# Audio tower: convolution, relative-bias attention, and a quantised gated feed-forward

A Trainium2 kernel in raw Bass, and a series of changes to it. Each change is traced through the code, then its result is given.

Each engine has its own instruction queue and walks the same steps b, with steps 2 to 11 inside `Fori` loops; every stage in `PE_ORDER`, `DVE_ORDER` and `ACT_ORDER` carries an offset, so a step works on several of the 16 blocks at once. PSUM banks 0 to 3 rotate among the score pieces `P1` and `P2`, banks `OB` and `OB + 1` take the `PV` products, and banks `MB` and `MB + 1` are shared by the stages listed in the two `MISC` rings. The Sync queue stacks the split queries and keys into `qS` and `kS`, adds the negated row maximum `mneg` as an extra row, loads `x` and spills `hall`. The queues are ordered against each other by counting semaphores: a stage waits until the producer's count covers its block and until the last reader of the buffer it overwrites has counted. After the block loop a second part runs the quantised gated feed-forward.

## The inputs

The reference program's inputs, by name, type and shape:

~~~text
x: float32 [16, 256, 128]
L0_tok_W: float32 [256, 640]
L0_tok_b: float32 [256]
L0_tok_gamma: float32 [256]
L0_tok_beta: float32 [256]
L0_tok_running_mean: float32 [256]
L0_tok_running_var: float32 [256]
L0_attn_Wq: float32 [256, 256]
L0_attn_Wk: float32 [256, 256]
L0_attn_Wv: float32 [256, 256]
L0_attn_Wo: float32 [256, 256]
L0_attn_bo: float32 [256]
L0_attn_rel_emb: float32 [32, 16]
L0_ffn_w_gate: float32 [768, 256]
L0_ffn_w_up: float32 [768, 256]
L0_ffn_w_down: float32 [256, 768]
~~~

## The kernel

This version passes the check below. Parts that the changes do not touch are left out, as marked.

~~~python
import itertools
import math
from contextlib import ExitStack
import numpy as np
import concourse.bass as bass
from concourse import mybir
F32, F16, BF16 = mybir.dt.float32, mybir.dt.float16, mybir.dt.bfloat16
I16, U16, I32 = mybir.dt.int16, mybir.dt.uint16, mybir.dt.int32
ALU = mybir.AluOpType
ACT = mybir.ActivationFunctionType
X = mybir.AxisListType.X
ABSMAX = bass.bass_isa.ReduceOp.absmax
B, T, D = 16, 256, 128
CTX = 5
N = T - CTX + 1
TT = N // 2
C = 256
H, DH = 16, 16
KT = C // 128
NP = 256
G = 4
INNER, MT = 768, 6
BUCKETS, MAXDIST = 32, 128
LINE = TT - 1 + N
MASKED = -3.0e38
EPS = 1e-5
QMAX, WQMAX, BLOCK = 32767.0, 7.0, 32
FLOOR = 1e-12
CH, UW = 8, 3 * 2 * N
P1_ROWS, P2_ROWS = 65, 66
TWO_ONES = float(np.ones(2, np.float16).view(np.float32)[0])
W_CONV, W_Q, W_K, W_V, W_O, W_GATE, W_UP, W_DOWN = range(8)
def bucket_onehot():
    n = np.arange(-(TT - 1), N)
    large = BUCKETS // 2 + (np.log(np.maximum(n, 1) / (BUCKETS // 2)) / math.log(MAXDIST / (BUCKETS // 2))
                            * (BUCKETS - BUCKETS // 2)).astype(np.int64)
    bucket = np.where(n < BUCKETS // 2, n, np.minimum(large, BUCKETS - 1))
    hot = ((np.arange(BUCKETS)[:, None] == bucket[None, :]) & (n >= 0)[None, :]).astype(np.float32)
    return np.concatenate([hot, hot[:, ::-1]], axis=1)
def diagonals():
    eye, anti = np.eye(128, dtype=np.float32), np.zeros((128, TT), np.float32)
    anti[:TT] = np.eye(TT, dtype=np.float32)[::-1]
    return np.concatenate([eye, anti], axis=1)
def audio_tower(nc, x, cw, cb, gamma, beta, rmean, rvar, wq, wk, wv, wo, bo, rel, wg, wu, wd, hot, eyes, out):
    with ExitStack() as ctx:
        def sb(name, shape, dt=F32, scope=None):
            return (scope or ctx).enter_context(nc.sbuf_tensor(name, shape, dt))
        def sem(name):
            return ctx.enter_context(nc.semaphore(name))
        ps = ctx.enter_context(nc.psum_tensor("ps", [128, 8, 512], F32))
        line_t = nc.dram_tensor("line_t", (H, LINE), F32)
        line_n = nc.dram_tensor("line_n", (H, LINE), BF16)
        res = nc.dram_tensor("res", (B, TT, 2 * C), F32)
        up_raw = nc.dram_tensor("up_raw", (CH, 2, 128, UW), F32)
# ... lines 55 to 72 left out
        S = {n: sem(n) for n in names}
        def wait(eng, name, count):
            if isinstance(count, int) and count <= 0:
                return
            eng.wait_ge(S[name], count)
        def from_zero(eng, end, body):
            body(0)
            with eng.Fori(1, end) as i:
                body(i)
        def unregistered(eng, b):
            if not isinstance(b, int):
                eng.wait_ge(S["ident"], 2)
        def valued(eng, count):
            return count if isinstance(count, int) else eng.compute_val(count)
        pa = ctx.enter_context(ExitStack())
        def sba(name, shape, dt=F32):
            return sb(name, shape, dt, pa)
# ... lines 90 to 107 left out
        FF, NB = MT * C, MT * C // BLOCK
# ... lines 109 to 135 left out
        LATE = 4 * 2 * C
# ... lines 137 to 150 left out
        def bcast(v):
            return bass.AP(v.tensor, v.offset, [[0, 128], [1, C]])
        def ff_view(i):
            return ff_n[i].rearrange("p (m c) -> p m c", m=MT if i < 2 else 2)
# ... lines 155 to 168 left out
        def bank_dst(group, part):
            n = len(group)
            _, w, k, m, _ = group[0]
            cols = w.shape[3]
            flat = w[:, part, :, :].rearrange("p k c -> p (k c)")
            at = k * cols + m * 128
            return flat[:, at:at + n * 128], n
        def heads(km, i):
            if i < 2:
                return sq_n[:, i, km // 2, :].rearrange("p (s m r) -> p m r s", s=8, m=2)[:, km % 2]
            return sq_n[:, i, km // 2, km % 2 * 128:km % 2 * 128 + 128]
        def square(w, part, km, i):
            cols = w[:, part, km // 2, km % 2 * 128:km % 2 * 128 + 128]
            return cols.rearrange("p (r s) -> p r s", s=8) if i < 2 else cols
        def spread(pe, first, end, bank, at):
            pe.wait_ge(S["wamax"], end)
            for i in range(first, end):
                last = nc.tensor.transpose(ps[:, bank, at + (i - first) * 128:at + (i - first + 1) * 128],
                                           wam[:, i:i + 1].broadcast_to([128, 128]), identf[:])
            last.then_inc(S["wspread"], 1)
# ... lines 189 to 205 left out
            def step(ins):
                ins.then_inc(S["cbx_r"], 1)
                pool.wait_ge(S["cbx_r"], next(done))
# ... lines 209 to 218 left out
        CBX = 2 + 1 + 3 * 3 - 1
# ... lines 220 to 244 left out
        LO_CONV = len(banks)
        LO_Q, LO_K, LO_V, LO_O = (LO_CONV + 4 * (i + 1) for i in range(4))
# ... lines 247 to 269 left out
        def dve_first(dve):
# ... lines 271 to 278 left out
            for t in (qh, ql, kh, kl):
                nc.vector.memset(t[:, :, N:NP], 0.0).then_inc(S["dve_init"], 1)
            nc.vector.memset(mneg[:, N:NP], 0.0).then_inc(S["dve_init"], 1)
            dve.wait_ge(S["lines_ps"], 2)
            nc.vector.tensor_copy(lt_s[:, TT - 1:LINE], ps[0:H, 0, TT - 1:LINE]).then_inc(S["lines_sb"], 1)
# ... lines 284 to 312 left out
            nc.vector.tensor_copy(qks[:, 1:2], wscale[:, W_K:W_K + 1]).then_inc(S["dve_init"], 1)
            for t in va:
                nc.vector.memset(t[:, :, :, DH:32], 1.0).then_inc(S["dve_init"], 1)
            lo_of(dve, len(banks))
# ... lines 317 to 334 left out
                nc.tensor.matmul(ps[0:H, i, 0:LINE], rel_s, hot_s[:, i * LINE:(i + 1) * LINE],
                                 start=True, stop=True).then_inc(S["lines_ps"], 1)
            pe.wait_ge(S["ident"], 16)
            pe.wait_ge(S["cw_in"], 16)
            for j, group in enumerate(banks):
                for n, g in enumerate(group):
                    last = nc.tensor.transpose(ps[:, 2 + j, n * 128:(n + 1) * 128], g[0], identf[:])
                last.then_inc(S["wT_ps"], 1)
            pe_step(pe, -3, 1)
            spread(pe, 0, 1, 4, 256)
            pe.wait_ge(S["vec_ready"], 2)
            pe.wait_ge(S["lines_sb"], 4)
            for k in range(KT):
                last = nc.tensor.transpose(ps[:, 0, k * 128:(k + 1) * 128], var[:, k:k + 1].broadcast_to([128, 128]),
                                           identf[:])
            last.then_inc(S["rstd_ps"], 1)
            spread(pe, 1, 5, 5, 0)
        OB, MB = 4, 6
        def pieces(kind, off, first, end):
            return [(kind, off, n) for n in range(first, end)]
        P2, P1 = pieces("P2", 0, 0, 12), pieces("P1", 1, 0, 12)
        PE_ORDER = [("mT", 0, 0), ("q", 1, 0), ("q", 1, 1), ("k", 1, 0), ("k", 1, 1)] + P2[0:4] + [
                    ("conv", 2, 0), P2[4], ("conv", 2, 1), ("x2T", -1, 0), P2[5], ("conv", 2, 2), P2[6], ("PV", 0, 0),
                    ("conv", 2, 3), P2[7], ("conv", 2, 4), P2[8], ("conv", 2, 5), P2[9], ("PV", 0, 1), P2[10], P2[11],
                    ("v", 1, 0), P1[0], ("v", 1, 1), P1[1], ("PV", 0, 2), P1[2], P1[3], ("xT", 3, 0), P1[4],
                    ("PV", 0, 3), P1[5], P1[6], ("OT0", 0, 0), ("OT1", 0, 0), P1[7], P1[8], ("onT", 0, 0), P1[9],
                    P1[10], ("xnT", 2, 0), P1[11], ("wo", 0, 0), ("wo", 0, 1)]
        DVE_ORDER = [("h2", -1), ("stats2", -1), ("ql", 1), ("kl", 1), ("ax", -2)] + P2 + P1[0:4] + [
                     ("stats", 2), P1[4], ("xl", 3), P1[5], ("on", 0, 0), P1[6], ("on", 0, 1), P1[7], P1[8], P1[9],
                     ("onl", 0), P1[10], P1[11], ("xnl", 2)]
        ACT_ORDER = [("mneg", 0), ("qh", 1), ("kh", 1), ("xn2", -1)] + P2[0:3] + [("x2", -1)] + P2[3:7] + [
                     ("osb", 0, 0)] + P2[7:10] + [("relu", 2)] + P2[10:12] + [
                     ("osb", 0, 1), ("va", 1), ("osb", 0, 2), ("xh", 3), ("osb", 0, 3), ("xn", 2), ("onh", 0),
                     ("xnh", 2)]
        FF_BANKS = len(ff_banks)
        FF_BANK = [0, 1, 2]
        FF_DVE = {(-2, ("stats", 2)): [("wlo", 0, 2)], (-1, P1[2]): [("wlo", 0, 3)],
                  (B - 1, P2[11]): [("ffabs", 0)], (B - 1, ("on", 0, 1)): [("ffint", 0)],
                  (B - 1, ("onl", 0)): [("ffval", 0), ("ffpow", 0)],
                  (B, ("stats2", -1)): [("fflo", 0, j) for j in range(FF_BANKS)], (B, ("ax", -2)): [("ax", -1)]}
        FF_ACT = {(-2, ("relu", 2)): [("whi", 0, 2)], (-1, ("relu", 2)): [("whi", 0, 3)],
                  (-1, ("va", 1)): [("flipT", 0, i) for i in range(4)],
                  (-1, ("xh", 3)): [("flipT", 0, i) for i in range(4, 8)],
                  (B - 1, ("onh", 0)): [("ffhi", 0, j) for j in range(FF_BANKS)]}
        FF_PE = {(B - 1, ("onT", 0, 0)): [("ffspread", 0, 0)],
                 (B - 1, ("wo", 0, 1)): [("ffT", 0, j) for j in range(FF_BANKS)]}
        for i in range(8):
            FF_PE[-1, P1[i]] = [("flip", 0, i)]
        ORDERS = {"pe": (PE_ORDER, FF_PE), "dve": (DVE_ORDER, FF_DVE), "act": (ACT_ORDER, FF_ACT)}
        def step_order(engine, b):
            order, extra = ORDERS[engine]
            if not isinstance(b, int):
                return order
            todo = []
            for st in order:
                if runs(b, st[1]):
                    todo += [st] + extra.get((b, st), [])
            return todo
        MISC = [[("q", "ql_r", 1, 1, 1), ("conv", "relu_r", 1, 1, 2), ("xnT", "xnl_r", 1, 1, 2)],
                [("mT", "mneg_r", 1, 1, 0), ("k", "kl_r", 1, 1, 1), ("x2T", "x2_r", 1, 1, -1), ("v", "va_r", 1, 1, 1),
                 ("xT", "xl_r", 1, 1, 3), ("OT0", "on_r", 2, 1, 0), ("onT", "onl_r", 1, 1, 0)]]
        misc_at = {m[0]: (r, i) for r, ring in enumerate(MISC) for i, m in enumerate(ring)}
        misc_bank = {name: MB + r for name, (r, i) in misc_at.items()}
        misc_bank |= {"OT1": OB + 1, "wo": OB}
        PIECES = [st for st in PE_ORDER if st[0] in ("P1", "P2")]
        score_bank = {(kind, n): i % 4 for i, (kind, off, n) in enumerate(PIECES)}
        def runs(b, off):
            return not isinstance(b, int) or 0 <= b + off < B
        def misc_free(pe, stage, b):
            if stage not in misc_at:
                return
            r, i = misc_at[stage]
            i -= 1
            for back in range(5):
                while i >= 0:
                    _, name, per, n, off = MISC[r][i]
                    if runs(b - back if isinstance(b, int) else b, off):
                        return wait(pe, name, per * (b - back + off) + n)
                    i -= 1
                i += len(MISC[r])
        def score_free(pe, st, b):
            i = PIECES.index(st) - 4
            for back in range(5):
                while i >= 0:
                    kind, off, n = PIECES[i]
                    if runs(b - back if isinstance(b, int) else b, off):
                        return wait(pe, "sb_r" if kind == "P2" else "mx_r", 12 * (b - back + off) + n + 1)
                    i -= 4
                i += len(PIECES)
        def piece_heads(n):
            g, j = n // 3, n % 3
            if j == 2:
                return range(4 * g, 4 * g + 4), TT
            return range(4 * g + 2 * j, 4 * g + 2 * j + 2), N
        def three(out_ap, pairs):
            todo = []
            for (ah, al), (bh, bl) in pairs:
                todo += [(ah, bh), (al, bh), (ah, bl)]
            for i, (a, w) in enumerate(todo):
                last = nc.tensor.matmul(out_ap, a, w, start=(i == 0), stop=(i == len(todo) - 1))
            return last
        def pe_step(pe, b, par):
            odd = 1 - par
            for st in step_order("pe", b):
                name, off = st[0], st[1]
                part = st[2] if len(st) > 2 else 0
                c = b + off
                if name in misc_bank:
                    bank = ps[:, misc_bank[name], :]
                if name == "ffT":
                    wait(pe, "wdq_w", 1)
                    wait(pe, "sb_r", 12 * B)
                    for n, g in enumerate(ff_banks[part]):
                        last = nc.tensor.transpose(ps[:, FF_BANK[part], n * 128:(n + 1) * 128], g[0], identf[:])
                    last.then_inc(S["ffT_ps"], 1)
                elif name == "ffspread":
                    wait(pe, "sb_r", 12 * B)
                    spread(pe, 5, 6, 3, 0)
# ... lines 453 to 463 left out
                elif name == "conv":
                    if part == 0:
                        if isinstance(c, int) and c == 0:
                            wait(pe, "wT_lo", LO_CONV)
                        wait(pe, "xh_r", c + 1)
                        wait(pe, "xl_r", c + 1)
                        misc_free(pe, name, b)
                    t = part // 3
# ... lines 472 to 493 left out
                elif name in ("q", "k"):
# ... lines 495 to 503 left out
                    todo += [(w[:, 0, k, cols], xnl[:, k]) for k in range(KT)]
                    todo += [(w[:, 1, k, cols], xnh[:, k]) for k in range(KT)]
                    for i, (a, v) in enumerate(todo):
                        last = nc.tensor.matmul(bank[:, part * N:(part + 1) * N], a, v, start=(i == 0),
# ... lines 508 to 510 left out
                elif name == "v":
# ... lines 512 to 516 left out
                    last = three(bank[0:TT, part * C:(part + 1) * C],
                                 [((xnh[:, k, rows], xnl[:, k, rows]), (wvT[:, 0, k], wvT[:, 1, k]))
                                  for k in range(KT)])
                    if part == 1:
                        last.then_inc(S["v_ps"], 1)
                elif name == "P1":
                    if part == 0:
                        if isinstance(c, int) and c == 0:
# ... lines 525 to 533 left out
                    for n, hd in enumerate(heads):
                        last = nc.tensor.matmul(dst[:, n * w:(n + 1) * w], qS[odd][0:P1_ROWS, hd, qt],
                                                kS[odd][0:P1_ROWS, hd, 0:w], start=False, stop=True,
                                                skip_group_check=True)
                    last.then_inc(S["p1_ps"], 1)
                elif name == "mT":
                    wait(pe, "mx_r", 12 * (c + 1))
                    misc_free(pe, name, b)
                    for t in range(2):
                        last = nc.tensor.matmul(bank[0:H, t * TT:(t + 1) * TT], mx[0:TT, t, :], identf[0:TT, 0:TT],
                                                start=True, stop=True)
                    last.then_inc(S["mT_ps"], 1)
                elif name == "P2":
                    if part == 0:
                        wait(pe, "mneg_in", 16 * (c + 1))
                    score_free(pe, st, b)
                    heads, w = piece_heads(part)
                    kt = slice(TT, N) if w == TT else slice(0, TT)
                    for n, hd in enumerate(heads):
                        last = nc.tensor.matmul(ps[0:TT, score_bank[name, part], n * w:(n + 1) * w],
                                                kS[par][0:P2_ROWS, hd, kt], qS[par][0:P2_ROWS, hd, N - w:N],
                                                start=True, stop=True)
                    last.then_inc(S["p2_ps"], 1)
                elif name == "PV":
                    g, vc = part, va[odd if off else par]
                    wait(pe, "exp_r", 12 * c + 3 * (g + 1))
                    wait(pe, "va_r", c + 1)
                    wait(pe, "osb_r", 4 * c + g - 1)
                    if g == 0:
                        wait(pe, "h2_r", c)
                    elif g == 1:
                        wait(pe, "on_r", 2 * c)
                    p = pt[0:TT, g % 2]
                    for i in range(4):
                        nc.tensor.matmul(ps[32 * i:32 * i + 32, OB + g % 2, 0:N], vc[0:TT, 0, 4 * g + i, :],
                                         p[:, i // 2, (i % 2) * N:(i % 2) * N + N], start=True, stop=True,
                                         skip_group_check=True)
                    for i in range(4):
                        last = nc.tensor.matmul(ps[32 * i:32 * i + 32, OB + g % 2, TT:N],
                                                vc[0:TT, 1, 4 * g + i, :], p[:, 2, i * TT:(i + 1) * TT],
                                                start=False, stop=True, skip_group_check=True)
                    last.then_inc(S["pv_ps"], 1)
                elif name in ("OT0", "OT1"):
                    t = int(name[2])
                    wait(pe, "osb_r", 4 * (c + 1))
                    misc_free(pe, name, b)
                    for g in range(G):
                        last = nc.tensor.transpose(bank[0:TT, g * 128:(g + 1) * 128],
                                                   osb[:, g, t * TT:(t + 1) * TT], identf[:])
                    last.then_inc(S["oT_ps"], 1)
                elif name == "onT":
                    wait(pe, "on_r", 2 * (c + 1))
                    misc_free(pe, name, b)
                    for k in range(KT):
                        for t in range(2):
                            last = nc.tensor.transpose(bank[:, k * N + t * TT:k * N + (t + 1) * TT],
                                                       on[0:TT, t, k * 128:(k + 1) * 128], identf[0:TT, 0:TT])
                    last.then_inc(S["onT_ps"], 1)
                elif name == "wo":
                    if part == 0:
                        if isinstance(c, int) and c == 0:
                            wait(pe, "wT_lo", LO_O)
                        wait(pe, "onh_r", c + 1)
                        wait(pe, "onl_r", c + 1)
                        misc_free(pe, name, b)
                    rows = slice(part * TT, (part + 1) * TT)
                    last = three(bank[0:TT, part * C:(part + 1) * C],
                                 [((onh[:, k, rows], onl[:, k, rows]), (woT[:, 0, k], woT[:, 1, k]))
                                  for k in range(KT)])
                    if part == 1:
                        last.then_inc(S["wo_ps"], 1)
                elif name == "x2T":
                    wait(pe, "xn2_r", 2 * (c + 1))
                    misc_free(pe, name, b)
                    for k in range(KT):
                        for t in range(2):
                            last = nc.tensor.transpose(bank[:, k * N + t * TT:k * N + (t + 1) * TT],
                                                       xn2[0:TT, t, k * 128:(k + 1) * 128], identf[0:TT, 0:TT])
                    last.then_inc(S["x2T_ps"], 1)
        def misc(stage):
            return ps[:, misc_bank[stage], :]
        def whole(ap):
            return ap[:].rearrange("p k n -> p (k n)")
        def hall_of(c):
            return hall[0:TT, c, :] if isinstance(c, int) else hall[0:TT, bass.ds(c, 1), :].rearrange("p a n -> p (a n)")
        def x2t_of(c):
            return x2t[:, c] if isinstance(c, int) else x2t[:, bass.ds(c, 1)].rearrange("p a k n -> p (a k) n")
# ... lines 621 to 630 left out
        def ff_integers(dve, i):
            v, vi = (t[i].rearrange("p (a b) -> p a b", b=BLOCK) for t in (ff_n, ff_i))
            dve.wait_ge(S["wdq_s"], 2 * i + 2)
            nc.vector.tensor_tensor(vi, v, ff_r[i].unsqueeze(2).broadcast_to([128, NB, BLOCK]), ALU.mult
                                    ).then_inc(S["wdq_i"], 1)
        def ff_values(dve, i):
            v, vi = (t[i].rearrange("p (a b) -> p a b", b=BLOCK) for t in (ff_n, ff_i))
            dve.wait_ge(S["wdq_i"], i + 1)
            nc.vector.tensor_tensor(v, vi, ff_s[i].unsqueeze(2).broadcast_to([128, NB, BLOCK]), ALU.mult
                                    ).then_inc(S["wdq_w"], 1)
        def dve_step(dve, b, par):
            for st in step_order("dve", b):
                name, off = st[0], st[1]
# ... lines 644 to 679 left out
                elif name == "xl":
                    wait(dve, "xh_r", c + 1)
                    wait(dve, "conv_ps", c)
                    nc.vector.tensor_tensor(xl[:], misc("xT")[:, 0:T], xh[:], ALU.subtract).then_inc(S["xl_r"], 1)
                elif name in ("stats", "stats2"):
                    if name == "stats":
# ... lines 686 to 710 left out
                elif name == "on":
# ... lines 712 to 717 left out
                    nc.vector.tensor_tensor(on[0:TT, t].rearrange("p (h e) -> p h e", e=DH), src[:, :, 0:DH],
                                            rc[0:TT, t].unsqueeze(2).broadcast_to([TT, H, DH]), ALU.mult
                                            ).then_inc(S["on_r"], 1)
                elif name == "onl":
                    wait(dve, "onh_r", c + 1)
                    wait(dve, "wo_ps", c)
                    nc.vector.tensor_tensor(whole(onl), misc("onT")[:, 0:2 * N], whole(onh), ALU.subtract
                                            ).then_inc(S["onl_r"], 1)
                elif name == "h2":
                    wait(dve, "wo_ps", c + 1)
                    wait(dve, "hb_r", c + 1)
                    nc.vector.scalar_tensor_tensor(hall_of(c), misc("wo")[0:TT], wscale[0:TT, W_O:W_O + 1], hall_of(c),
                                                   ALU.mult, ALU.add).then_inc(S["h2_r"], 1)
                elif name == "ax":
                    wait(dve, "x2_r", c + 1)
                    dst = amax_x[:, c:c + 1] if isinstance(c, int) else amax_x[:, bass.ds(c, 1)]
                    nc.vector.tensor_reduce(dst, x2t_of(c), mybir.AxisListType.XY, ALU.max, apply_absolute_value=True
                                            ).then_inc(S["ax_r"], 1)
        def act_step(act, b, par):
            odd = 1 - par
            for st in step_order("act", b):
# ... lines 739 to 754 left out
                elif name == "flipT":
                    i = st[2]
                    act.wait_ge(S["flipT_ps"], i + 1)
                    nc.scalar.activation(biasT[0:TT, 2 * i:2 * i + 2].rearrange("p h n -> p (h n)"),
                                         ps[0:TT, OB + i % 2, 0:2 * N], ACT.Copy).then_inc(S["biasT_r"], 1)
                elif name == "osb":
                    g = st[2]
                    wait(act, "pv_ps", 4 * c + g + 1)
                    if g == 0:
                        wait(act, "oT_ps", 2 * c)
                    nc.scalar.activation(osb[:, g], ps[:, OB + g % 2, 0:N], ACT.Copy).then_inc(S["osb_r"], 1)
                elif name == "xh":
                    wait(act, "xT_ps", c + 1)
                    wait(act, "conv_ps", c)
                    nc.scalar.activation(xh[:], misc("xT")[:, 0:T], ACT.Copy).then_inc(S["xh_r"], 1)
                elif name == "relu":
                    wait(act, "conv_ps", c + 1)
                    wait(act, "xn_r", 2 * c)
                    wait(act, "hb_r", c)
                    nc.scalar.activation(h[0:TT], misc("conv")[0:TT].rearrange("p (t c) -> p t c", t=2), ACT.Relu,
                                         scale=wscale[0:TT, 0:1]).then_inc(S["relu_r"], 1)
                elif name in ("xn", "xn2"):
                    if name == "xn":
                        src, dst, r, o, sfx, read = h, xn, rstd, nb, "", "xnT_ps"
                    else:
                        src, dst, r, o, sfx, read = (hall_of(c).rearrange("p (t c) -> p t c", t=2), xn2, rstd2, nb2, "2",
                                                     "x2T_ps")
                    wait(act, f"nb{sfx}_r", c + 1)
                    wait(act, read, c)
                    for t in range(2):
                        nc.scalar.activation(dst[0:TT, t], src[0:TT, t], ACT.Identity, bias=o[0:TT, t:t + 1],
                                             scale=r[0:TT, t:t + 1]).then_inc(S[f"xn{sfx}_r"], 1)
                elif name == "mneg":
                    wait(act, "mT_ps", c + 1)
                    wait(act, "mneg_in", 16 * c)
                    nc.scalar.activation(mneg[:, 0:N], misc("mT")[0:H, 0:N], ACT.Copy, scale=-1.0
                                         ).then_inc(S["mneg_r"], 1)
                elif name == "xnh":
                    wait(act, "xnT_ps", c + 1)
                    wait(act, "v_ps", c)
                    nc.scalar.activation(whole(xnh), misc("xnT")[:, 0:2 * N], ACT.Copy).then_inc(S["xnh_r"], 1)
                elif name in ("qh", "kh"):
                    hi, col = (qh, 0) if name == "qh" else (kh, 1)
                    if isinstance(c, int) and c == 0:
                        wait(act, "dve_init", INIT)
                    wait(act, name[0] + "_ps", c + 1)
                    wait(act, "stack_in", 96 * c)
                    nc.scalar.activation(hi[:, :, 0:N], misc(name[0])[:, 0:2 * N].rearrange("p (m n) -> p m n", m=2),
                                         ACT.Copy, scale=qks[:, col:col + 1]).then_inc(S[name + "_r"], 1)
                elif name == "va":
                    wait(act, "v_ps", c + 1)
                    wait(act, "pv_ps", 4 * (c - 1))
                    nc.scalar.activation(va[odd][0:TT, :, :, 0:DH],
                                         misc("v")[0:TT].rearrange("p (t h e) -> p t h e", t=2, h=H), ACT.Copy,
                                         scale=wscale[0:TT, W_V:W_V + 1]).then_inc(S["va_r"], 1)
                elif name == "onh":
                    wait(act, "onT_ps", c + 1)
                    wait(act, "wo_ps", c)
                    nc.scalar.activation(whole(onh), misc("onT")[:, 0:2 * N], ACT.Copy).then_inc(S["onh_r"], 1)
                elif name == "x2":
                    wait(act, "x2T_ps", c + 1)
                    nc.scalar.activation(x2t_of(c), misc("x2T")[:, 0:2 * N].rearrange("p (k n) -> p k n", k=KT),
                                         ACT.Copy).then_inc(S["x2_r"], 1)
        def pool_norm(pool, c, m, v, r, o, sfx):
            wait(pool, f"mv{sfx}_r", 2 * (c + 1))
            wait(pool, f"xn{sfx}_r", 2 * c)
            nc.gpsimd.tensor_tensor(v[0:TT], m[0:TT, :, 1], epsc[0:TT], ALU.add).then_inc(S[f"ve{sfx}_r"], 1)
            nc.gpsimd.tensor_tensor(o[0:TT], m[0:TT, :, 0], minus[0:TT], ALU.mult).then_inc(S[f"nm{sfx}_r"], 1)
            wait(pool, f"ve{sfx}_r", c + 1)
            nc.gpsimd.tensor_tensor(r[0:TT], v[0:TT], nhalf[0:TT], ALU.pow).then_inc(S[f"rstd{sfx}_r"], 1)
            wait(pool, f"rstd{sfx}_r", c + 1)
            wait(pool, f"nm{sfx}_r", c + 1)
            nc.gpsimd.tensor_tensor(o[0:TT], o[0:TT], r[0:TT], ALU.mult).then_inc(S[f"nb{sfx}_r"], 1)
        def pool_step(pool, b, par):
            if runs(b, -1):
                pool_norm(pool, b - 1, mv2, ve2, rstd2, nb2, "2")
            if runs(b, 2):
                c = b + 2
                wait(pool, "relu_r", c + 1)
                nc.gpsimd.tensor_tensor(h[0:TT], h[0:TT], bc[0:TT, 1:2, :].broadcast_to([TT, 2, C]), ALU.mult
                                        ).then_inc(S["v1_r"], 1)
                wait(pool, "v1_r", c + 1)
                nc.gpsimd.tensor_tensor(h[0:TT], h[0:TT], bc[0:TT, 2:3, :].broadcast_to([TT, 2, C]), ALU.add
                                        ).then_inc(S["h_r"], 1)
            if runs(b, 2):
                pool_norm(pool, c, mv, ve, rstd, nb, "")
                wait(pool, "h_r", c + 1)
                hc = hall_of(c).rearrange("p (t c) -> p t c", t=2)
                nc.gpsimd.tensor_tensor(hc, h[0:TT], bc[0:TT, 3:4, :].broadcast_to([TT, 2, C]), ALU.add
                                        ).then_inc(S["hb_r"], 1)
        def load_x(sp, c):
            unregistered(sp, c)
            wait(sp, "xT_ps", c)
            src = x[c] if isinstance(c, int) else x[bass.ds(c, 1)].rearrange("a t d -> (a t) d")
            sp.dma_start(xin[:], src.rearrange("(a p) d -> p a d", p=128)).then_inc(S["x_in"], 16)
        def sp_step(sp, b, par):
            odd = 1 - par
            if runs(b, 0):
                unregistered(sp, b)
                wait(sp, "mneg_r", b + 1)
                sp.dma_start(qS[par][P1_ROWS:P2_ROWS], mneg[:]).then_inc(S["mneg_in"], 16)
            if isinstance(b, int) and b == B - 1:
                wait(sp, "p1_ps", 12 * B)
                wait(sp, "conv_ps", B)
                sp.dma_start(ff_view(0), ff_dram[0]).then_inc(S["ff_in0"], 16)
            if runs(b, 1):
                c = b + 1
                if isinstance(c, int) and c == 0:
                    wait(sp, "pool_init", 2)
                    wait(sp, "dve_init", INIT)
                for nm, dst, parts in (("q", qS[odd], ((qh, (0, 2)), (ql, (1,)))),
                                       ("k", kS[odd], ((kh, (0, 1)), (kl, (2,))))):
                    done = valued(sp, 12 * (c - 1))
                    for (src, rows), ready in zip(parts, ("h_r", "l_r")):
                        wait(sp, nm + ready, c + 1)
                        if ready == "h_r":
                            wait(sp, "p2_ps", done)
                        for i in rows:
                            sp.dma_start(dst[16 * i:16 * i + DH], src[:]).then_inc(S["stack_in"], 16)
            if runs(b, 3):
                load_x(sp, b + 3)
            if runs(b, -1):
                c = b - 1
                unregistered(sp, c)
                wait(sp, "h2_r", c + 1)
                if isinstance(c, int):
                    sp.dma_start(res.ap()[c], hall[0:TT, c, :]).then_inc(S["spilled"], 16)
                else:
                    sp.dma_start(res.ap()[bass.ds(c, 1)].rearrange("a p n -> (a p) n"),
                                 hall[0:TT, bass.ds(c, 1), :].rearrange("p a n -> p (a n)")).then_inc(S["spilled"], 16)
        INIT = 2 + 2 + 4 + 1 + 1 + 2
        with nc.Block() as block:
            @block.tensor
            def _(pe):
                pe_first(pe)
                for b in range(-2, 2):
                    pe_step(pe, b, b % 2)
                with pe.Fori(1, 6) as k:
                    for par in range(2):
                        pe_step(pe, 2 * k + par, par)
                for b in range(12, 17):
                    pe_step(pe, b, b % 2)
            @block.vector
            def _(dve):
                dve_first(dve)
                for b in range(-2, 2):
                    dve_step(dve, b, b % 2)
                with dve.Fori(1, 6) as k:
                    for par in range(2):
                        dve_step(dve, 2 * k + par, par)
                for b in range(12, 17):
                    dve_step(dve, b, b % 2)
            @block.scalar
            def _(act):
# ... lines 909 to 911 left out
                with act.Fori(1, 6) as k:
                    for par in range(2):
                        act_step(act, 2 * k + par, par)
                for b in range(12, 17):
                    act_step(act, b, b % 2)
            @block.gpsimd
            def _(pool):
# ... lines 919 to 921 left out
                with pool.Fori(1, 6) as k:
                    for par in range(2):
                        pool_step(pool, 2 * k + par, par)
                for b in range(12, 17):
                    pool_step(pool, b, b % 2)
            @block.sync
            def _(sp):
# ... lines 929 to 931 left out
                with sp.Fori(1, 6) as k:
                    for par in range(2):
                        sp_step(sp, 2 * k + par, par)
                for b in range(12, 17):
                    sp_step(sp, b, b % 2)
                sp.wait_ge(S["spilled"], 16 * B)
        pa.close()
        TL = 2 * CH
# ... lines 940 to 948 left out
        def small(dve, ins):
            done[0] += 1
            ins.then_inc(S["sc_r"], 1)
            dve.wait_ge(S["sc_r"], done[0])
        def least(dve, unit, to):
            small(dve, nc.vector.reciprocal(col["t"], col[unit]))
            small(dve, nc.vector.tensor_scalar(col[to], col["t"], FLOOR, None, ALU.mult))
        def step_of(dve, name, least_step, s, inv):
            small(dve, nc.vector.tensor_scalar(col[s], col[name], 1.0 / QMAX, least_step, ALU.mult, ALU.max))
            small(dve, nc.vector.reciprocal(col[inv], col[s]))
            scalars_at[inv] = done[0]
        def times(dve, to, a, b):
            small(dve, nc.vector.tensor_tensor(col[to], col[a], b, ALU.mult))
        SPREAD = ["ax", "ag", "au", "ap", "ao"]
        def spread_at(name):
            i = SPREAD.index(name)
            return ps[:, 6 + i // 4, i % 4 * 128:(i % 4 + 1) * 128]
        def over_partitions(pe, name):
            wait(pe, "ared", SPREAD.index(name) + 1)
            nc.tensor.transpose(spread_at(name), col[name].broadcast_to([128, 128]), identf[:]).then_inc(S["par"], 1)
        def gathered(dve, name):
            wait(dve, "par", SPREAD.index(name) + 1)
            small(dve, nc.vector.tensor_reduce(col["p" + name], spread_at(name), X, ALU.max))
        XC = 2 * KT * N
        xf = x2t[:].rearrange("p b k n -> p (b k n)")
        xq = xf.bitcast(F16)
        SEQ = [("g", t) for t in range(TL - 2)] + [("u", 0), ("g", TL - 2), ("u", 1), ("g", TL - 1)]
# ... lines 976 to 989 left out
        def banks_of(kind, t):
            half = place[kind, t] % 2
            return ps[:, 3 * half:3 * half + 3, 0:2 * N]
        def banks_free(pe, kind, t):
            if place[kind, t] >= 2:
                before, n = SEQ[place[kind, t] - 2]
                wait(pe, "g_r" if before == "g" else "raw_r", n + 1)
        def three_rows(ap):
            return ap.rearrange("p (j n) -> p j n", j=3)
        RING, KEPT = 5, 5
# ... lines 1000 to 1006 left out
        SPILLED = TL - KEPT
        away = [xf[:, i * UW:(i + 1) * UW] for i in range(5)]
        TURN = list(range(TL - 1, SPILLED - 1, -1)) + list(range(SPILLED))
# ... lines 1010 to 1016 left out
        def uq_slot(n):
            return gq[(n + 1) % 3][:]
        def uq_free(eng, n):
            if n < 3:
                wait(eng, "p_r", TL - 2 + n)
            else:
                wait(eng, "o_r", n - 2)
        def raw_there(eng, n):
            if TURN[n] < SPILLED:
                wait(eng, f"raw_in{TURN[n]}", 16)
# ... lines 1027 to 1039 left out
        def turned(j):
            return ps[:, 6 + j % 2, :]
        hin = [xf[:, UW + i * 2 * C:UW + (i + 1) * 2 * C] for i in range(4)]
        y = [xf[:, 3 * UW + i * 2 * C:3 * UW + (i + 1) * 2 * C] for i in range(4)]
        def pieces_of(c):
            if c == 0:
                return [(m, m + 1) for m in range(MT)]
            return [(0, 3), (3, 6)]
        def pieces_before(c):
            return sum(len(pieces_of(i)) for i in range(c))
        def part(t, m, e):
            return t[:, m:e].rearrange("p m n -> p (m n)")
        def o_part(c, m, e):
            return gat[:, 2 * c + m // 3, m % 3 * 2 * N:(m % 3 + e - m) * 2 * N]
        with nc.Block() as block:
            @block.vector
            def _(dve):
                nc.vector.tensor_reduce(col["ax"], amax_x[:], X, ALU.max).then_inc(S["ared"], 1)
                gathered(dve, "ax")
                step_of(dve, "pax", FLOOR, "step_x", "inv_x")
# ... lines 1060 to 1067 left out
                def largest_gate(t):
                    wait(dve, "g_r", t + 1)
                    nc.vector.tensor_reduce(amax[:, 0, t:t + 1], gat[:, t], X, ALU.max,
                                            apply_absolute_value=True).then_inc(S["ag_r"], 1)
# ... lines 1072 to 1074 left out
                def largest_up(t):
                    wait(dve, "raw_r", t + 1)
                    nc.vector.tensor_reduce(amax[:, 1, t:t + 1], raw[t % RING], X, ALU.max,
                                            apply_absolute_value=True).then_inc(S["au_r"], 1)
                def late_low(j):
                    group = late[j]
                    dve.wait_ge(S["ff_hi"], first_late + j + 1)
                    nc.vector.scalar_tensor_tensor(bank_dst(group, 1)[0], turned(j),
                                                   winv[:, group[0][4]:group[0][4] + 1], bank_dst(group, 0)[0],
                                                   ALU.mult, ALU.subtract).then_inc(S["ff_lo"], 1)
# ... lines 1085 to 1145 left out
                def largest_o(n):
                    wait(dve, "o_r", n + 1)
                    nc.vector.tensor_reduce(amax[:, 3, n:n + 1], gat[:, TURN[n]], X, ALU.max,
                                            apply_absolute_value=True).then_inc(S["ao_r"], 1)
# ... lines 1150 to 1227 left out
                def high(c):
                    wait(act, "xi_r", c + 1)
                    nc.scalar.activation(xq[:, c * 2 * XC:c * 2 * XC + XC], xi, ACT.Copy).then_inc(S["xqh_r"], 1)
                def keep(t):
                    wait(act, "g_ps", t + 1)
                    nc.scalar.activation(three_rows(gat[:, t]), banks_of("g", t), ACT.Copy).then_inc(S["g_r"], 1)
                def late_high(j):
                    group = late[j]
                    act.wait_ge(S["winv_s"], 4)
                    act.wait_ge(S["ffT_ps"], first_late + j + 1)
                    nc.scalar.activation(bank_dst(group, 0)[0], turned(j), ACT.Copy,
                                         scale=winv[:, group[0][4]:group[0][4] + 1]).then_inc(S["ff_hi"], 1)
# ... lines 1240 to 1272 left out
                def up_integers(n):
                    raw_there(act, n)
                    uq_free(act, n)
                    nc.scalar.activation(uq_slot(n), raw_of(n), ACT.Copy, scale=col["inv_u"]
                                         ).then_inc(S["uq_r"], 1)
# ... lines 1278 to 1300 left out
            def _(pool):
                for t in range(TL):
                    wait(pool, "sig_r", t + 1)
                    wait(pool, "p_r", t - 1)
                    nc.gpsimd.tensor_scalar(sq[t % 2][:], sig[t % 2][:], 65536.0, 0.0, ALU.mult, ALU.add
                                            ).then_inc(S["sq_r"], 1)
# ... lines 1307 to 1320 left out
                def load(k, s):
                    if k == 0:
                        wait(sp, "uq_r", TURN.index(2) + 1)
                    else:
                        wait(sp, f"y_r{s}", k)
                    sp.dma_start(hin[s][0:TT], res.ap()[4 * k + s]).then_inc(S[f"h_in{s}"], 16)
                def store(k, s):
                    wait(sp, f"y_r{s}", k + 1)
                    sp.dma_start(out[4 * k + s].rearrange("(t p) c -> p t c", p=TT),
                                 y[s][0:TT].rearrange("p (t c) -> p t c", t=2)).then_inc(S[f"y_out{s}"], 16)
# ... lines 1331 to 1339 left out
def kernel(x, L0_tok_W, L0_tok_b, L0_tok_gamma, L0_tok_beta, L0_tok_running_mean, L0_tok_running_var, L0_attn_Wq,
# ... lines 1341 to 1349 left out
    for name, a in given.items():
        arrays["in_" + name] = np.ascontiguousarray(a)
        args[name] = nc.dram_tensor("in_" + name, arrays["in_" + name].shape, F32, kind="ExternalInput").ap()
    out = nc.dram_tensor("out", (B, N, C), F32, kind="ExternalOutput").ap()
# ... lines 1354 to 1357 left out
~~~

## The check

Each version is built for the chip and then run in the instruction-level simulator with its race detector on. The run must end, and the outputs must be finite and agree with the reference within bounds. A version can fail by a data race (a PSUM bank conflict among them), a semaphore race, a deadlock, NaN or inf, wrong values, a read of memory that it has not written, or a refusal by the build. The simulator fills memory that was never written with NaN and refuses most reads of bytes that still belong to an earlier tile.

## Change 1, to the kernel above

~~~diff
--- before.py
+++ after.py
@@ -849,10 +849,6 @@
             sp.dma_start(xin[:], src.rearrange("(a p) d -> p a d", p=128)).then_inc(S["x_in"], 16)
         def sp_step(sp, b, par):
             odd = 1 - par
-            if runs(b, 0):
-                unregistered(sp, b)
-                wait(sp, "mneg_r", b + 1)
-                sp.dma_start(qS[par][P1_ROWS:P2_ROWS], mneg[:]).then_inc(S["mneg_in"], 16)
             if isinstance(b, int) and b == B - 1:
                 wait(sp, "p1_ps", 12 * B)
                 wait(sp, "conv_ps", B)
@@ -882,6 +878,10 @@
                 else:
                     sp.dma_start(res.ap()[bass.ds(c, 1)].rearrange("a p n -> (a p) n"),
                                  hall[0:TT, bass.ds(c, 1), :].rearrange("p a n -> p (a n)")).then_inc(S["spilled"], 16)
+            if runs(b, 1):
+                c = b + 1
+                wait(sp, "mneg_r", c + 1)
+                sp.dma_start(qS[odd][P1_ROWS:P2_ROWS], mneg[:]).then_inc(S["mneg_in"], 16)
         INIT = 2 + 2 + 4 + 1 + 1 + 2
         with nc.Block() as block:
             @block.tensor
~~~

The DMA that copies `mneg` into row `P1_ROWS` of `qS` moves from the head of `sp_step` for a block to the tail of the step before it, addressed as `qS[odd]` with `c = b + 1`, and its `unregistered` call goes. Two things are to be checked: whether every block's `P2` reads its own row under `mneg_in`, and whether the `mneg_r` wait inside `Fori` is sound without `unregistered`.

With `runs(b, 1)` and `c = b + 1`, steps -1 to 14 issue one such DMA each, for blocks 0 to 15. Block c has the parity `odd` of step c - 1, which is `par` in step c, where `P2` reads `qS[par][0:P2_ROWS, ...]` after `wait(pe, "mneg_in", 16 * (c + 1))`. Earlier in the same Sync step the stack DMAs pass the `p2_ps` wait at `12 * (c - 1)`, so block c - 2, the previous reader of that row, is done; `P1` stops at row 64. ACT refills `mneg` only once `mneg_in` reaches `16 * c`. Each `P2` reads its own row.

`unregistered` emits only `eng.wait_ge(S["ident"], 2)`, which concerns neither `mneg` nor `qS`. The loop already holds `wait(sp, nm + ready, c + 1)` in the same computed form without it.

The DMA keeps its place in the queue, directly after step b's spill where there is one. Its `mneg_r` count comes from `mT` after block c's `P1` pieces, whose stack DMAs stand ahead, as does `load_x(sp, b + 3)`. No later DMA is needed.

Verdict: it passes the check.

Result: the version passed the check.

## Change 2, on top of change 1

~~~diff
--- before.py
+++ after.py
@@ -353,31 +353,31 @@
         def pieces(kind, off, first, end):
             return [(kind, off, n) for n in range(first, end)]
         P2, P1 = pieces("P2", 0, 0, 12), pieces("P1", 1, 0, 12)
-        PE_ORDER = [("mT", 0, 0), ("q", 1, 0), ("q", 1, 1), ("k", 1, 0), ("k", 1, 1)] + P2[0:4] + [
-                    ("conv", 2, 0), P2[4], ("conv", 2, 1), ("x2T", -1, 0), P2[5], ("conv", 2, 2), P2[6], ("PV", 0, 0),
+        PE_ORDER = [("mT", 0, 0), ("OT0", -1, 0), ("OT1", -1, 0), ("q", 1, 0), ("q", 1, 1), ("k", 1, 0), ("k", 1, 1)
+                    ] + P2[0:3] + [("onT", -1, 0), P2[3], ("conv", 2, 0), P2[4], ("conv", 2, 1), ("wo", -1, 0),
+                    ("wo", -1, 1), P2[5], ("conv", 2, 2), P2[6], ("PV", 0, 0),
                     ("conv", 2, 3), P2[7], ("conv", 2, 4), P2[8], ("conv", 2, 5), P2[9], ("PV", 0, 1), P2[10], P2[11],
-                    ("v", 1, 0), P1[0], ("v", 1, 1), P1[1], ("PV", 0, 2), P1[2], P1[3], ("xT", 3, 0), P1[4],
-                    ("PV", 0, 3), P1[5], P1[6], ("OT0", 0, 0), ("OT1", 0, 0), P1[7], P1[8], ("onT", 0, 0), P1[9],
-                    P1[10], ("xnT", 2, 0), P1[11], ("wo", 0, 0), ("wo", 0, 1)]
-        DVE_ORDER = [("h2", -1), ("stats2", -1), ("ql", 1), ("kl", 1), ("ax", -2)] + P2 + P1[0:4] + [
-                     ("stats", 2), P1[4], ("xl", 3), P1[5], ("on", 0, 0), P1[6], ("on", 0, 1), P1[7], P1[8], P1[9],
-                     ("onl", 0), P1[10], P1[11], ("xnl", 2)]
-        ACT_ORDER = [("mneg", 0), ("qh", 1), ("kh", 1), ("xn2", -1)] + P2[0:3] + [("x2", -1)] + P2[3:7] + [
+                    ("v", 1, 0), P1[0], ("v", 1, 1), P1[1], ("PV", 0, 2), P1[2], ("x2T", -1, 0), P1[3], ("xT", 3, 0),
+                    P1[4], ("PV", 0, 3)] + P1[5:11] + [("xnT", 2, 0), P1[11]]
+        DVE_ORDER = [("on", -1, 0), ("on", -1, 1), ("ql", 1), ("kl", 1), ("ax", -2)] + P2[0:3] + [("onl", -1)
+                     ] + P2[3:7] + [("h2", -1)] + P2[7:9] + [("stats2", -1)] + P2[9:12] + P1[0:4] + [
+                     ("stats", 2), P1[4], P1[5], ("xl", 3)] + P1[6:12] + [("xnl", 2)]
+        ACT_ORDER = [("mneg", 0), ("qh", 1), ("kh", 1)] + P2[0:3] + [("onh", -1)] + P2[3:7] + [
                      ("osb", 0, 0)] + P2[7:10] + [("relu", 2)] + P2[10:12] + [
-                     ("osb", 0, 1), ("va", 1), ("osb", 0, 2), ("xh", 3), ("osb", 0, 3), ("xn", 2), ("onh", 0),
-                     ("xnh", 2)]
+                     ("osb", 0, 1), ("xn2", -1), ("va", 1), ("osb", 0, 2), ("x2", -1), ("xh", 3), ("osb", 0, 3),
+                     ("xn", 2), ("xnh", 2)]
         FF_BANKS = len(ff_banks)
         FF_BANK = [0, 1, 2]
         FF_DVE = {(-2, ("stats", 2)): [("wlo", 0, 2)], (-1, P1[2]): [("wlo", 0, 3)],
-                  (B - 1, P2[11]): [("ffabs", 0)], (B - 1, ("on", 0, 1)): [("ffint", 0)],
-                  (B - 1, ("onl", 0)): [("ffval", 0), ("ffpow", 0)],
-                  (B, ("stats2", -1)): [("fflo", 0, j) for j in range(FF_BANKS)], (B, ("ax", -2)): [("ax", -1)]}
+                  (B - 1, P2[11]): [("ffabs", 0)], (B, ("on", -1, 1)): [("ffint", 0)],
+                  (B, ("onl", -1)): [("ffval", 0), ("ffpow", 0)], (B, ("ax", -2)): [],
+                  (B, ("stats2", -1)): [("fflo", 0, j) for j in range(FF_BANKS)] + [("ax", -1)]}
         FF_ACT = {(-2, ("relu", 2)): [("whi", 0, 2)], (-1, ("relu", 2)): [("whi", 0, 3)],
                   (-1, ("va", 1)): [("flipT", 0, i) for i in range(4)],
                   (-1, ("xh", 3)): [("flipT", 0, i) for i in range(4, 8)],
-                  (B - 1, ("onh", 0)): [("ffhi", 0, j) for j in range(FF_BANKS)]}
-        FF_PE = {(B - 1, ("onT", 0, 0)): [("ffspread", 0, 0)],
-                 (B - 1, ("wo", 0, 1)): [("ffT", 0, j) for j in range(FF_BANKS)]}
+                  (B, ("onh", -1)): [("ffhi", 0, j) for j in range(FF_BANKS)]}
+        FF_PE = {(B, ("onT", -1, 0)): [("ffspread", 0, 0)],
+                 (B, ("wo", -1, 1)): [("ffT", 0, j) for j in range(FF_BANKS)]}
         for i in range(8):
             FF_PE[-1, P1[i]] = [("flip", 0, i)]
         ORDERS = {"pe": (PE_ORDER, FF_PE), "dve": (DVE_ORDER, FF_DVE), "act": (ACT_ORDER, FF_ACT)}
@@ -391,11 +391,11 @@
                     todo += [st] + extra.get((b, st), [])
             return todo
         MISC = [[("q", "ql_r", 1, 1, 1), ("conv", "relu_r", 1, 1, 2), ("xnT", "xnl_r", 1, 1, 2)],
-                [("mT", "mneg_r", 1, 1, 0), ("k", "kl_r", 1, 1, 1), ("x2T", "x2_r", 1, 1, -1), ("v", "va_r", 1, 1, 1),
-                 ("xT", "xl_r", 1, 1, 3), ("OT0", "on_r", 2, 1, 0), ("onT", "onl_r", 1, 1, 0)]]
+                [("mT", "mneg_r", 1, 1, 0), ("OT0", "on_r", 2, 1, -1), ("k", "kl_r", 1, 1, 1), ("onT", "onl_r", 1, 1, -1),
+                 ("wo", "h2_r", 1, 1, -1), ("v", "va_r", 1, 1, 1), ("x2T", "x2_r", 1, 1, -1), ("xT", "xl_r", 1, 1, 3)]]
         misc_at = {m[0]: (r, i) for r, ring in enumerate(MISC) for i, m in enumerate(ring)}
         misc_bank = {name: MB + r for name, (r, i) in misc_at.items()}
-        misc_bank |= {"OT1": OB + 1, "wo": OB}
+        misc_bank["OT1"] = OB + 1
         PIECES = [st for st in PE_ORDER if st[0] in ("P1", "P2")]
         score_bank = {(kind, n): i % 4 for i, (kind, off, n) in enumerate(PIECES)}
         def runs(b, off):
@@ -559,9 +559,7 @@
                     wait(pe, "exp_r", 12 * c + 3 * (g + 1))
                     wait(pe, "va_r", c + 1)
                     wait(pe, "osb_r", 4 * c + g - 1)
-                    if g == 0:
-                        wait(pe, "h2_r", c)
-                    elif g == 1:
+                    if g == 1:
                         wait(pe, "on_r", 2 * c)
                     p = pt[0:TT, g % 2]
                     for i in range(4):
~~~

The stages from `OT0` to `wo` move into the following step, `wo` joins the second `MISC` ring, later stages are reordered, and `PV` drops its `h2_r` wait. Two things are to be checked: whether each write to the `OB` and `MB + 1` banks waits for the previous contents' last reader, and whether the new orders of all engines, `ff` stages included, leave no cycle of waits.

From step 0 of the block loop, bank `OB` now holds only `PV` 0 and 2. `osb_r` at `4 * c + g - 1` covers `osb` 2 of block c - 1 for g = 0 and `osb` 0 of block c for g = 2; no `wo` result remains there for `h2_r` to guard. In bank `OB + 1`, `OT1` waits for `4 * (c + 1)` and `PV` 1 for `on_r` at `2 * c`. In bank `MB + 1`, ring order `mT`, `OT0`, `k`, `onT`, `wo`, `v`, `x2T`, `xT` equals the order in `PE_ORDER`, and `misc_free` waits for the predecessor's reader: `wo` for `onl_r`, `v` for `h2_r`. Every overwrite follows the last read.

Block b - 1's chain advances with step b's pieces: `onT`, `onh` and `onl` after `P2[2]`, `wo` after `P2[4]`, `h2` after `P2[6]`, `stats2` after `P2[8]`, `xn2` after `P2[11]`, `x2T` after `P1[2]`. Pool's norm for b - 1 opens its step. Through `score_free`, PE's `P2[7]` needs DVE's `P2[3]`, which precedes `h2`.

At step `B`, `ffval` follows `onl`, `ffT` follows `wo`, `ffhi` precedes `xn2`, and `fflo` and `ax` follow `stats2`. None of these waits points backwards.

Verdict: it passes the check.

Result: the version passed the check.

## Change 3, to the kernel above

~~~diff
--- before.py
+++ after.py
@@ -360,7 +360,7 @@
                     ("PV", 0, 3), P1[5], P1[6], ("OT0", 0, 0), ("OT1", 0, 0), P1[7], P1[8], ("onT", 0, 0), P1[9],
                     P1[10], ("xnT", 2, 0), P1[11], ("wo", 0, 0), ("wo", 0, 1)]
         DVE_ORDER = [("h2", -1), ("stats2", -1), ("ql", 1), ("kl", 1), ("ax", -2)] + P2 + P1[0:4] + [
-                     ("stats", 2), P1[4], ("xl", 3), P1[5], ("on", 0, 0), P1[6], ("on", 0, 1), P1[7], P1[8], P1[9],
+                     ("stats", 2), P1[4], P1[5], ("on", 0, 0), P1[6], ("on", 0, 1), P1[7], ("xl", 3), P1[8], P1[9],
                      ("onl", 0), P1[10], P1[11], ("xnl", 2)]
         ACT_ORDER = [("mneg", 0), ("qh", 1), ("kh", 1), ("xn2", -1)] + P2[0:3] + [("x2", -1)] + P2[3:7] + [
                      ("osb", 0, 0)] + P2[7:10] + [("relu", 2)] + P2[10:12] + [
~~~

On the Vector engine, `xl` for block `b + 3` moves from between `P1[4]` and `P1[5]` to after `P1[7]`, behind both `on` stages. Two things are to be checked: whether the `xl_r` count that `misc_free` requires before `OT0` can be reached before `on` needs the output of `OT0`, and whether `misc("xT")` and `xh` still hold that block's data when `xl` reads them.

In step b, `misc_free` for `OT0` steps back one place in the second `MISC` ring, to `("xT", "xl_r", 1, 1, 3)`, and waits for `xl_r` at b + 4. At b = 0 that is 4. `xl` adds one per block, and blocks 0 to 2 belong to earlier steps, so the count is 3 until DVE runs `xl` for block 3 in step 0. That `xl` now stands behind both `on` stages. `on` is the reader of `OT0`: the entry `("OT0", "on_r", 2, 1, 0)` frees the bank on it.

The Trainium skill's page "PSUM — Partial Sum Buffer" states that VectorE's queue is strict FIFO, so `xl` cannot pass `on`. The circle closes: `on` part 0 needs the `oT_ps` count that `OT0` adds, `OT0` needs `xl_r` at 4, and the fourth `xl` needs `on` to leave the queue.

The data would have held. The next writer of `misc("xT")` is `OT0` itself, and `xh` is refilled only after `conv_ps` covers block 3. Step 0 never ends; `onT` and ACT's `onh` stop behind it.

Verdict: it deadlocks.

Result: the version deadlocked.

~~~text
DeadlockException: Deadlock detected!
simulate(): machine quiescent with 47 timeline(s) still parked — deadlock:
  core 0 I-2679: parked on SemWait { wait: SyncWait { sync_type: semaphore, id: 177, ant_name: Some("oT_ps"), wait_mode: sem_ge_imm, wait_value: Some(1), wait_reg: None }, receive_overhead_ns: 7 }
  core 0 I-2681: parked on DeviceAcquire { device: Engine { engine: DVE, component: WAIT_STAGE }, role: OTHER, parts: DeviceParts { mask: 65535, mode: 0 } }
  core 0 I-2683: parked on DeviceAcquire { device: Engine { engine: DVE, component: WAIT_STAGE }, role: OTHER, parts: DeviceParts { mask: 65535, mode: 0 } }
  core 0 I-2685: parked on DeviceAcquire { device: Engine { engine: DVE, component: WAIT_STAGE }, role: OTHER, parts: DeviceParts { mask: 65535, mode: 0 } }
[cut]
~~~

## Change 4, on top of change 2

~~~diff
--- before.py
+++ after.py
@@ -847,6 +847,10 @@
             sp.dma_start(xin[:], src.rearrange("(a p) d -> p a d", p=128)).then_inc(S["x_in"], 16)
         def sp_step(sp, b, par):
             odd = 1 - par
+            if runs(b, 0):
+                unregistered(sp, b)
+                wait(sp, "mneg_r", b + 1)
+                sp.dma_start(qS[par][P1_ROWS:P2_ROWS], mneg[:]).then_inc(S["mneg_in"], 16)
             if isinstance(b, int) and b == B - 1:
                 wait(sp, "p1_ps", 12 * B)
                 wait(sp, "conv_ps", B)
@@ -876,10 +880,6 @@
                 else:
                     sp.dma_start(res.ap()[bass.ds(c, 1)].rearrange("a p n -> (a p) n"),
                                  hall[0:TT, bass.ds(c, 1), :].rearrange("p a n -> p (a n)")).then_inc(S["spilled"], 16)
-            if runs(b, 1):
-                c = b + 1
-                wait(sp, "mneg_r", c + 1)
-                sp.dma_start(qS[odd][P1_ROWS:P2_ROWS], mneg[:]).then_inc(S["mneg_in"], 16)
         INIT = 2 + 2 + 4 + 1 + 1 + 2
         with nc.Block() as block:
             @block.tensor
~~~

The DMA of `mneg` into row `P1_ROWS` of `qS` moves from the tail of `sp_step` to the head of the next step, addressed as `qS[par]` and preceded by `unregistered`. Two things are to be checked: whether the row's earlier `P2` readers have finished before it is overwritten, and whether the queue's waits on `mneg_r` and `h2_r` can all be met without a later DMA of that queue.

Row `P1_ROWS` of `qS[par]` was last read by `P2` of block b - 2, the previous block of that parity. In step b - 1 the stack DMAs for `c = b` pass the `p2_ps` wait at `12 * (c - 1)`; with twelve counts per block, that covers blocks 0 to b - 2. The moved DMA stands behind that wait in the same queue. `P1` reads rows 0 to 64 only, and block b's own `P2` waits for `mneg_in` at `16 * (c + 1)`. The row is free when written and filled when read.

`mneg_r` at b + 1 comes from ACT's `mneg`, after `mT`, after block b's `P1` pieces in step b - 1. Their stack DMAs, and the `x` load for block b + 2 that ACT's `xh` needs, were issued in Sync step b - 1. The spill's `h2_r` at b comes from `h2`, after `wo`, which stands behind `P2[0:5]` of block b. Those pieces need this step's `mneg` DMA, which is ahead of the spill. `unregistered` asks `ident` for 2, and `pe_first` already waits for 16. Neither wait needs a later DMA.

Verdict: it passes the check.

Result: the version passed the check.
